# A change to a kernel

A Trainium2 kernel in raw Bass. Each change is traced through the code before it is run; then its result is given, and at the end why.

## The inputs

From the reference program:

~~~python
kernel_name = 'mk_gnn_preln_d4_gnn_r32_650ca6'
~~~

The reference program's inputs, by name, type and shape:

~~~text
x: float32 [3125, 128]
src: int32 [100000]
dst: int32 [100000]
L0_gnn_W1: float32 [128, 256]
L0_gnn_b1: float32 [256]
L0_gnn_W2: float32 [256, 128]
L0_gnn_b2: float32 [128]
L0_gnn_eps: float32 []
L1_gnn_W1: float32 [128, 128]
L1_gnn_b1: float32 [128]
L1_gnn_W2: float32 [128, 128]
L1_gnn_b2: float32 [128]
L2_gnn_W1: float32 [4, 128, 128]
L2_gnn_b1: float32 [4, 128]
L2_gnn_W2: float32 [4, 128, 128]
L2_gnn_b2: float32 [4, 128]
L2_gnn_gamma: float32 [4, 128]
L2_gnn_beta: float32 [4, 128]
L3_gnn_l1_w: float32 [3, 128, 128]
L3_gnn_l1_b: float32 [3, 128]
L3_gnn_bn_gamma: float32 [384]
L3_gnn_bn_beta: float32 [384]
L3_gnn_l2_w: float32 [3, 384, 128]
L3_gnn_l2_b: float32 [3, 128]
L3_gnn_fp_w: float32 [384, 128]
L3_gnn_fp_b: float32 [128]
~~~

## The kernel

This version passes the check below. Parts that the changes do not touch are left out, as marked.

~~~python
from contextlib import ExitStack
import concourse.bass as bass
from concourse import mybir
F32 = mybir.dt.float32
BF16 = mybir.dt.bfloat16
F16 = mybir.dt.float16
I32 = mybir.dt.int32
ALU = mybir.AluOpType
ACT = mybir.ActivationFunctionType
AX = mybir.AxisListType
P = 128
CH = 128
GC = 2
# ... lines 14 to 18 left out
GW = 20
# ... lines 20 to 38 left out
def build(nc, a, out):
    N, D = a["x"].shape
    E = a["src"].shape[0]
    assert D == P
    PN = divisor(N, P)
# ... lines 44 to 46 left out
    BT = 5
    HT = (NT - 1) // 2
    G = -(-E // GE)
    G = -(-G // (2 * HG)) * 2 * HG
# ... lines 51 to 53 left out
    NCH = G * GC
# ... lines 55 to 58 left out
    KWS = [NTP + r * NT for r in RESTS]
# ... lines 60 to 64 left out
    PD = PN + 1
# ... lines 66 to 72 left out
    HC = HG * GC
    assert (2 * HC) % RING == 0 and HC >= RING + HG and HC % 2 == 0 and NCH % 2 == 0
    LAYERS = a["L2_gnn_W1"].shape[0]
    FW = P + 2
# ... lines 77 to 79 left out
    SPANS, j0 = [], 0
# ... lines 81 to 85 left out
    NC = len(SPANS)
    SPANS3, j0 = [], 0
# ... lines 88 to 94 left out
    with ctx:
# ... lines 96 to 101 left out
        RW = KR * GE
        OHW = -(-KWP // 64) * 64
        IOW = sum(KWS[:3]) + P
        SRW = max(RW, HC * P // 2)
        FTW = (STEPS + 1) * 16
        ADJ = sb("ADJ", [P, NT, AW], BF16)
        HPb = sb("HPb", [P, max(NT * 2 * FW + 2048, RING * OHW + 2 * HC * P + NT * GW, 8 * RW, 60 * P)], BF16)[:, :]
        XRf = sb("XRf", [P, max(NT * P, RW + SRW + sum(KWS[:2]) // 2 + 8 + P // 2 + GW * NT // 2 + FTW)], F32)[:, :]
        Zf = sb("Zf", [P, max(NT * P, 3 * NCH + (NCH + HC) // 2, 25 * P)], F32)[:, :]
        HP = HPb[:, 0:NT * 2 * FW].bitcast(F16).rearrange("p (t q f) -> p t q f", t=NT, q=2)
# ... lines 112 to 122 left out
        STW = sb("STW", [P, 4 * P], F32)
# ... lines 124 to 144 left out
        DI = small(NT)
        DEG = small(NT)
# ... lines 147 to 149 left out
        RS = small(NT)
        NBI = small(NT)
# ... lines 152 to 208 left out
        XRES = [XRf[:, j * P:(j + 1) * P] for j in range(NT)]
        XRES[0:6] = [Zf[:, j * P:(j + 1) * P] for j in range(6)]
        XRES[6], XRES[7], XRES[15] = (Zf[:, 3 * NCH + k * P:3 * NCH + (k + 1) * P] for k in range(3))
        MOVED = (0, 1, 2, 3, 4, 5, 6, 7, 15)
# ... lines 213 to 220 left out
        HB = Zf[:, 0:NT * P].bitcast(F16).rearrange("p (t q f) -> p t q f", t=NT, q=2)
# ... lines 222 to 228 left out
        di_d, s1_d = (dram(n, [N], F32) for n in ("di_d", "s1_d"))
# ... lines 230 to 234 left out
        s_in, s_w1, s_w, s_x, s_base, s_const, s_pad, s_rows = (sem("s_" + n) for n in
                                                          ("in", "w1", "w", "x", "base", "const", "pad", "rows"))
        s_dve0, s_dve1, s_act1, s_pool0 = (sem(n) for n in ("s_dve0", "s_dve1", "s_act1", "s_pool0"))
# ... lines 238 to 251 left out
        ev = {p: {n: sem(f"{p}_{n}") for n in ("agg red hi hp " + more).split()}
# ... lines 253 to 265 left out
        s_dout, s_dib, s_inv = sem("s_dout"), sem("s_dib"), sem("s_inv")
        s_dt, s_home = sem("s_dt"), sem("s_home")
# ... lines 268 to 281 left out
        def program(role, e):
# ... lines 283 to 298 left out
            if act:
# ... lines 300 to 309 left out
                e.dma_start(B_L0[:, :], a["L0_gnn_b1"].rearrange("(k p) -> p k", p=P),
                            allow_slow_non_contiguous=True).then_inc(s_w, 16)
                for q, n in enumerate(("b1", "b2", "gamma", "beta")):
                    e.dma_start(B_L2[:, q, :], a["L2_gnn_" + n].rearrange("l p -> p l"),
                                allow_slow_non_contiguous=True).then_inc(s_w, 16)
                for q, n in enumerate(("l1_b", "bn_gamma", "bn_beta", "l2_b")):
                    v = a["L3_gnn_" + n]
                    v = v.rearrange("q p -> p q") if len(v.shape) == 2 else v.rearrange("(q p) -> p q", p=P)
                    e.dma_start(B_L3[:, q, :], v, allow_slow_non_contiguous=True).then_inc(s_w, 16)
# ... lines 319 to 427 left out
            if sp:
                e.wait_ge(s_in, 16 * n_in)
                e.wait_ge(s_pad, 3)
                e.dma_start(base_d[0:G].rearrange("(k q) -> q k", k=KR),
                            dst_i[0:QG, :].rearrange("p (k e) -> p k e", k=KR)[:, :, 0],
                            allow_slow_non_contiguous=True).then_inc(s_base, 16)
                e.dma_start(base_d[G:G + 1].rearrange("(o n) -> o n", o=1), FL[0:1, 3:4]).then_inc(s_base, 16)
                e.wait_ge(s_base, 32)
                e.dma_start(ST[0:QG, 1, 0:KR].bitcast(I32), base_d[1:G + 1].rearrange("(k q) -> q k", k=KR),
                            allow_slow_non_contiguous=True).then_inc(s_base, 16)
# ... lines 438 to 440 left out
                e.dma_start(XS[0:PN], a["x"].rearrange("(t p) f -> p t f", p=PN)).then_inc(s_x, 16)
# ... lines 442 to 529 left out
        def first_norm(role, e, line, xs):
# ... lines 531 to 559 left out
            def low(tiles):
                for j in tiles:
                    e.wait_ge(E0["hi"], 2 * j + 3)
                    e.tensor_tensor(PIECES[j][0:PN, 1, :], ZSLOT[j % 6][0:PN], PIECES[j][0:PN, 0, :], ALU.subtract)\
                     .then_inc(E0["hp"], 1)
            def root():
                e.wait_ge(stats, 1)
                e.activation(SDV[0:PN], var, ACT.Sqrt, bias=EPSC[0:PN]).then_inc(sd, 1)
            def high(tiles):
                for j in tiles:
# ... lines 570 to 572 left out
                    if j >= 6:
                        e.wait_ge(E0["hp"], j - 4)
                    e.activation(PIECES[j][0:PN, 0, :], xs[0:PN, j, :], ACT.Relu, bias=NBI[0:PN, j:j + 1],
                                 scale=RS[0:PN, j:j + 1]).then_inc(E0["hi"], 1)
                    e.activation(ZSLOT[j % 6][0:PN], xs[0:PN, j, :], ACT.Relu, bias=NBI[0:PN, j:j + 1],
                                 scale=RS[0:PN, j:j + 1]).then_inc(E0["hi"], 1)
            return statistics, moments, scales, low, root, high
        def quick_build(role, e, after):
# ... lines 581 to 587 left out
            if role == "dve":
# ... lines 589 to 642 left out
                def part_a():
                    e.wait_ge(s_rowc, 6)
                    line(e.tensor_copy(PTH[:, 0:NCH], PT))
                    line(e.memset(PTH[:, NCH:NCH + HC], 0.0))
# ... lines 647 to 678 left out
            if role == "sp":
                def part_a():
# ... lines 681 to 688 left out
                    e.dma_start(col(flag_d), TMP[0:NT, 0:1], allow_slow_non_contiguous=True).then_inc(s_base, 16)
# ... lines 690 to 694 left out
            if role == "pe":
                def step(i, q):
# ... lines 697 to 710 left out
                def part_a():
                    with e.Fori(0, QS) as i:
                        step(i, 0)
                    with e.Fori(QS, PART_B) as i:
                        step(i, 1)
                def part_b():
                    with e.Fori(PART_B, 2 * QS) as i:
                        step(i, 1)
                    for q in range(2, KR):
                        with e.Fori(q * QS, (q + 1) * QS) as i:
                            step(i, q)
            if role == "act":
# ... lines 723 to 753 left out
                def part_b():
                    load_bases(PART_B - 1, 2)
                    e.wait_ge(s_x, 16)
# ... lines 757 to 765 left out
        def general_build(role, e):
# ... lines 767 to 774 left out
            if role == "dve":
# ... lines 776 to 780 left out
                e.wait_ge(s_x, 16)
# ... lines 782 to 788 left out
                def one_hots(w, c, k):
                    e.wait_ge(s_gox, w * NCH + c + 1)
# ... lines 791 to 794 left out
                for w in line.loop(GWN, 3):
                    line.sync()
                    e.wait_ge(s_goh, w * 2 * NCH + 2)
# ... lines 798 to 800 left out
                    with e.Fori(0, NCH // 2) as c:
                        for k in range(2):
                            one_hots(w, c * 2 + k, k)
                    e.wait_ge(s_gox, w * NCH + NCH + 2)
                    e.wait_ge(s_glo, w * 16 + 16)
                    acc = ACC[0:PD].rearrange("p (d t) -> p t d", t=NT)
                    hi = ADJ[0:PD, :, bass.ds(w * GW, GW)]
                    line(e.tensor_copy(hi, acc))
                    line.sync()
                    line(e.tensor_tensor(LOB[0:PD], acc, hi, ALU.subtract))
                line.sync()
            if role == "pe":
                def product(w, c, k, first, last):
                    e.wait_ge(s_goh, (w * NCH + c + 1) * 2 + 2)
                    e.matmul(ACC, OHG[k], OHK[k][:, 0:KV], start=first, stop=last,
                             skip_group_check=True).then_inc(s_gox, 1)
                with e.Fori(0, GWN) as w:
                    e.wait_ge(s_gline, w * 3 + 6)
                    product(w, 0, 0, True, False)
                    with e.Fori(0, NCH // 2 - 1) as c:
                        for k in range(2):
                            product(w, c * 2 + 1 + k, 1 - k, False, False)
                    product(w, NCH - 1, 1, False, True)
# ... lines 824 to 857 left out
        def layers(role, e, general, line):
            pe, act, dve, pool, sp = (role == r for r in ("pe", "act", "dve", "pool", "sp"))
            done = lambda s, n: e.wait_ge(s, n + 1)
            if pool:
                def home():
                    done(ev["L0"]["agg"], NC)
                    done(ev["L1a"]["hp"], NC)
                    for j in MOVED:
                        e.tensor_copy(XR[0:PN, j, :], XRES[j][0:PN]).then_inc(s_home, 1)
# ... lines 867 to 874 left out
            if dve:
# ... lines 876 to 881 left out
                n = SPANS[0][1]
# ... lines 883 to 888 left out
            def block(b):
                t = slice(b * BT, (b + 1) * BT) if isinstance(b, int) else bass.ds(b * BT, BT)
                return Zn[0:PN, t, :], HP[0:PN, t, 0, 0:P], HP[0:PN, t, 1, 0:P]
            ONE_SUM = ("L1a", "L2")
            def high_part(ph, b, z=None):
                zb, hi, lo = block(b)
                e.activation(hi, zb if z is None else z, ACT.Copy, scale=1.0 if ph in ONE_SUM else 1 / LOW)\
                 .then_inc(ev[ph]["hi"], 1)
            def low_part(ph, b, n, z=None):
                done(ev[ph]["hi"], n)
                zb, hi, lo = block(b)
                e.scalar_tensor_tensor(out=lo, in0=hi, scalar=-1.0 if ph in ONE_SUM else -LOW,
                                       in1=zb if z is None else z, op0=ALU.mult, op1=ALU.add)\
                 .then_inc(ev[ph]["hp"], 1)
            def tile_of(X, j):
                return X[0:PN, bass.ds(j, 1), :].rearrange("p o f -> p (o f)")
            def span(v, c):
                j0, n = SPANS[c]
                return v[:, j0 * PN:(j0 + n) * PN]
            def first_of(v, c, spans=SPANS):
                return v[:, 0:spans[c][1] * PN]
            def rows_of(v, c, spans=SPANS):
                n = spans[c][1]
                return v[0:PN, 0:n * P].rearrange("p (t f) -> p t f", f=P)
            def tiles_of(c, spans=SPANS):
                j0, n = spans[c]
                return range(j0, j0 + n)
            def sums(g, c, bank=0):
                return [first_of(PS[:, bank + 2 * (g % 2) + q, :], c) for q in range(2)]
            def each(v, c, spans=SPANS):
                j0, n = spans[c]
                return v[0:PN, j0:j0 + n].rearrange("p (t o) -> p t o", o=1).broadcast_to([PN, n, P])
            def sum_tiles(E_, H, c, accs, turned, group, before, spans=SPANS):
# ... lines 922 to 933 left out
                if general:
# ... lines 935 to 943 left out
                    e.sem_inc(E_["agg"], 1)
                else:
                    mm.then_inc(E_["agg"], 1)
            def turn_back(E_, c, off=0):
                done(E_["red"], c + 1)
                done(E_["x"], off + c)
                for m in range(SPANS[c][1]):
                    mm = e.transpose(PS[0:PN, 6, m * P:(m + 1) * P], GAT[:, m * PN:(m + 1) * PN], IDF[:, :])
                mm.then_inc(E_["tr"], 1)
            def di(j):
                return DI[0:PN, bass.ds(j, 1)]
            def z_of(j):
                return Zf[0:PN, bass.ds(j * P, P)]
            first_tile = {j0: c for c, (j0, n) in enumerate(SPANS)}
            E0 = ev["L0"]
            E1, E1b, E2 = ev["L1a"], ev["L1b"], ev["L2"]
            s_stat1, s_sd1, s_rs1 = s_ln[1]
# ... lines 961 to 966 stand in the diff
                    e.wait_ge(s_xg, 16)
                    statistics(range(NT))
                    moments()
                    scales()
                    low(range(NT))
                if act:
                    e.wait_ge(s_xg, 16)
                    root()
                    high(range(NT))
            if sp:
                if not general:
# ... lines 978 to 989 stand in the diff
                    e.dma_start(DT[0:NT, 0:nt * PN], deg_d[:, cols]).then_inc(s_dt, 16)
                    e.wait_ge(s_dt, k + 32)
                    if general:
                        done(E0["dg"], DG * c + 1)
# ... lines 994 to 1013 stand in the diff
                    line(e.tensor_scalar(z, z, 0.0, None, ALU.max))
                    line.sync()
                    e.tensor_reduce(MX[0:PN, ts], z, AX.X, ALU.max, negate=True).then_inc(E0["z"], 1)
                    if c == 0:
# ... lines 1018 to 1023 stand in the diff
                    line.sync()
                    for j in tiles_of(c):
# ... lines 1026 to 1032 stand in the diff
                    line(e.tensor_scalar(DIL[0:PN, ts], DI[0:PN, ts], LOW, None, ALU.mult))
                    line.sync()
                    line(e.tensor_tensor(RS[0:PN, ts], RS[0:PN, ts], DIL[0:PN, ts], ALU.mult))
                    line.sync()
                    line(e.scalar_tensor_tensor(out=NBI[0:PN, ts], in0=MV[0:PN, ts, 0], scalar=-1.0, in1=RS[0:PN, ts],
                                                op0=ALU.mult, op1=ALU.mult))
                    line.sync()
                    e.sem_inc(s_rs1, 1)
                    done(E0["ex"], j0 + nt)
                    for m, j in enumerate(tiles_of(c)):
                        line(e.tensor_scalar(z[:, m, :], XRES[j][0:PN], RS[0:PN, j:j + 1], NBI[0:PN, j:j + 1],
                                             ALU.mult, ALU.add))
                    line.sync()
# ... lines 1046 to 1057 stand in the diff
                    done(E0["zt"], n)
                    done(E0["d1"], 2 * c)
                    e.activation(first_of(GAT, c), first_of(ZT, c), ACT.Copy, scale=EPS0).then_inc(E0["ez"], 1)
                    for m in range(2):
                        done(E0["d1"], 2 * c + m + 1)
                        if m == 0:
# ... lines 1064 to 1069 stand in the diff
                                     accum_out=SE[0:PN, j:j + 1]).then_inc(E0["ex"], 1)
                        done(E0["ex"], j + 1)
                    e.wait_ge(s_stat1, n)
                    line(e.activation(SDV[0:PN, ts], MV[0:PN, ts, 1], ACT.Sqrt, bias=EPSC[0:PN]))
# ... lines 1074 to 1083 stand in the diff
                    done(E0["red"], c + 1)
                    done(E0["rg"], 2 * c + m)
                    e.matmul(first_of(HIDP, c), WB[:, m * P:(m + 1) * P], first_of(GAT, c), start=True, stop=True)\
                     .then_inc(E0["d1"], 1)
                def outputs0(c, m):
                    done(E0["rg"], 2 * c + m + 1)
                    if m == 0:
                        done(E0["z"], c)
                    for k in range(SPANS[c][1]):
                        mm = e.matmul(OUTP[0:PN, k * P:(k + 1) * P], HID[:, k * PN:(k + 1) * PN],
# ... lines 1094 to 1107 stand in the diff
                        for q in range(2):
                            mm = e.matmul(ZT[:, k * PN:(k + 1) * PN], PIECES[j][0:PN, q, :], IDB[0:PN, 0:PN],
# ... lines 1110 to 1118 stand in the diff
                        mm.then_inc(E0["dg"], 1)
                e.wait_ge(s_w, 16 * N_CONST)
                for c, (j0, nt) in enumerate(SPANS):
                    if c < 2:
                        e.wait_ge(s_adj, 1 + 2 * c)
                    if c >= 2:
                        done(E0["red"], c - 1)
                    acc = first_of(ACC0[c % 2], c)
                    for t in range(NT):
# ... lines 1128 to 1138 stand in the diff
                    if general:
                        for j in range(j0, j0 + nt):
                            for t in range(NT):
                                remainder_landed(0, j * NT + t + 1)
                                for q in range(2):
                                    mm = e.matmul(acc[:, (j - j0) * PN:(j - j0 + 1) * PN], PIECES[t][0:PN, q, :],
                                                  LOT[0:PN, 0:PN], start=False, stop=True, skip_group_check=True)
                                mm.then_inc(s_lom, 1)
                        e.wait_ge(s_lom, (j0 + nt) * NT + 1)
                        e.sem_inc(E0["agg"], 1)
                    else:
                        mm.then_inc(E0["agg"], 1)
# ... lines 1151 to 1161 stand in the diff
                e.wait_ge(s_inv, 1)
                line(e.tensor_copy(INVC, PS[:, 7, 0:1]))
                line.sync()
# ... lines 1165 to 1171 stand in the diff
                    done(E1["agg"], n)
                    done(E1["d1"], n - 1)
                    e.scalar_tensor_tensor(out=first_of(GAT, c), in0=sums(c, c)[0], scalar=1 / LOW,
                                           in1=first_of(DIB, c), op0=ALU.mult, op1=ALU.mult).then_inc(E1["red"], 1)
                    done(E1["d2"], n)
                    done(E1b["hi"], n - 1)
# ... lines 1178 to 1183 stand in the diff
                    for j in tiles_of(c):
                        xj = tile_of(XR, j)
# ... lines 1186 to 1192 stand in the diff
                    done(E1["d1"], n)
                    done(E1["d2"], n - 1)
# ... lines 1195 to 1200 stand in the diff
                def hidden(c):
                    done(E1["red"], c + 1)
                    e.matmul(first_of(PS[:, 4, :], c), WL1[:, 0], first_of(GAT, c), start=True, stop=True)\
                     .then_inc(E1["d1"], 1)
                def outputs(c):
                    done(E1["rg"], c + 1)
                    done(E1["z"], c)
                    for m in range(SPANS[c][1]):
                        mm = e.matmul(PS[0:PN, 5, m * P:(m + 1) * P], HID[:, m * PN:(m + 1) * PN], WL1[:, 1],
                                      start=True, stop=True)
                    mm.then_inc(E1["d2"], 1)
                e.wait_ge(s_sc[2], 1)
                e.matmul(PS[:, 7, 0:1], INV[0:1, :], ONEC[0:1, :], start=True, stop=True).then_inc(s_inv, 1)
                for c in range(NC):
                    def before(t):
# ... lines 1216 to 1222 stand in the diff
                            outputs(c - 1)
                    if c >= 2:
                        done(E1["red"], c - 1)
                    elif c == 0:
                        done(E0["red"], NC - 1)
                    acc = sums(c, c)[0]
                    sum_tiles(E1, HP, c, (acc, acc), False, 1, before)
            if dve:
                e.wait_ge(s_inv, 2)
                for c in range(NC):
                    n = c + 1
                    j0, nt = SPANS[c]
                    ts = slice(j0, j0 + nt)
# ... lines 1236 to 1240 left out
                    for m, j in enumerate(tiles_of(c)):
                        xj = tile_of(XR, j)
                        line(e.scalar_tensor_tensor(out=xj, in0=PS[0:PN, 6, m * P:(m + 1) * P], scalar=DI[0:PN, j:j + 1],
# ... lines 1244 to 1246 left out
                    for j in tiles_of(c):
                        line(stats_of(j))
                    line.sync()
                    for j in tiles_of(c):
# ... lines 1251 to 1254 left out
                    line(e.reciprocal(RS[0:PN, ts], SDV[0:PN, ts]))
                    line.sync()
                    line(e.tensor_scalar(RS[0:PN, ts], RS[0:PN, ts], LOW, None, ALU.mult))
                    line.sync()
                    line(e.scalar_tensor_tensor(out=NBI[0:PN, ts], in0=MV[0:PN, ts, 0], scalar=-1.0, in1=RS[0:PN, ts],
# ... lines 1260 to 1262 left out
                    z = rows_of(HIDN, c)
                    for m, j in enumerate(tiles_of(c)):
                        line(e.tensor_scalar(z[:, m, :], tile_of(XR, j), RS[0:PN, j:j + 1], NBI[0:PN, j:j + 1],
# ... lines 1266 to 1268 left out
                    e.scalar_tensor_tensor(out=HP[0:PN, ts, 1, 0:P], in0=z, scalar=0.0, in1=HP[0:PN, ts, 0, 0:P],
                                           op0=ALU.max, op1=ALU.subtract).then_inc(s_hp2, 1)
            if act:
                e.wait_ge(s_inv, 2)
                for c in range(NC):
                    n = c + 1
                    j0, nt = SPANS[c]
                    ts = slice(j0, j0 + nt)
                    done(E1b["agg"], n)
                    done(E1b["red"], n - 1)
                    e.activation(first_of(LOS, c), sums(NC + c, c)[1], ACT.Copy, scale=INVL).then_inc(E1b["lo"], 1)
                    e.wait_ge(s_stat, n)
                    e.activation(SDV[0:PN, ts], MV[0:PN, ts, 1], ACT.Sqrt, bias=EPSC[0:PN]).then_inc(s_sd, 1)
                    e.wait_ge(s_rs, n)
                    for j in tiles_of(c):
                        e.activation(HP[0:PN, j, 0, 0:P], tile_of(XR, j), ACT.Relu, bias=NBI[0:PN, j:j + 1],
                                     scale=RS[0:PN, j:j + 1]).then_inc(s_hi2, 1)
            if pe:
                for c in range(NC):
                    def before(t):
# ... lines 1289 to 1292 left out
                        if c == 0 and t in first_tile:
                            done(E1b["hp"], first_tile[t] + 1)
# ... lines 1295 to 1298 left out
                    else:
                        done(E1["red"], NC - 1 + c)
                    sum_tiles(E1b, HB, c, sums(NC + c, c), False, 2, before)
            if sp:
# ... lines 1303 to 1306 left out
                def rows_out(v, x):
                    e.dma_start(v.rearrange("(t p) -> p t", p=PN), x[0:PN], allow_slow_non_contiguous=True)\
                     .then_inc(s_dout, 16)
                def row_piece(v, r):
                    e.dma_start(ROWP[0:PN], bcast(v[r * PIECE:(r + 1) * PIECE], PN)).then_inc(s_dout, 16)
                done(E0["d2"], NC)
# ... lines 1313 to 1315 left out
                row_piece(di_d, 0)
# ... lines 1317 to 1319 left out
                for r in range(1, NB):
                    e.wait_ge(s_dout, 17 * (r + 1))
                    row_piece(di_d, r)
# ... lines 1323 to 1327 left out
                e.wait_ge(s_dout, 102)
                rows_out(s1_d, DEG)
            def bias2(q, l):
                return B_L2[:, q, bass.ds(l, 1)]
            def zc_of(j):
                return Zf[:, bass.ds(j * PN, PN)]
            def turned_block(b):
                return RB[b % 2][0:PN, 0:BT * P].rearrange("p (t f) -> p t f", f=P)
            if dve:
                absolute(e, line, SDV[:, 0:LAYERS], B_L2[:, Q_GA, :])
                absolute(e, line, RS[:, 0:LAYERS], B_L2[:, Q_BE, :])
                line.sync()
                line(e.scalar_tensor_tensor(out=SDV[:, 0:LAYERS], in0=SDV[:, 0:LAYERS], scalar=N ** 0.5,
                                            in1=RS[:, 0:LAYERS], op0=ALU.mult, op1=ALU.add))
# ... lines 1342 to 1344 left out
                line(e.reciprocal(RS[:, 0:LAYERS], SDV[:, 0:LAYERS]))
# ... lines 1346 to 1350 left out
            def row_sum(r, t):
                if t == 0:
                    e.wait_ge(s_dout, 33 + 17 * r)
                line(e.tensor_tensor_reduce(out=JUNK[0:PN], in0=ADJ[0:PN, t, r * PIECE:(r + 1) * PIECE],
                                            in1=ROWP[0:PN], scale=1.0, scalar=0.0, op0=ALU.mult,
                                            op1=ALU.add, accum_out=SUMS[0:PN, t, r:r + 1]))
                line.sync()
                if t == NT - 1:
                    if general:
                        rest_of_row_sums(3 + LAYERS, r)
                    if r < NB - 1:
                        e.sem_inc(s_dout, 1)
# ... lines 1363 to 1409 left out
            def rest_of_row_sums(group, r):
                for j in line.loop(BT, 3 * NT):
                    for t in line.loop(NT, 3):
                        line.sync()
                        remainder_landed(group, (r * BT + j) * NT + t + 1)
                        line(e.tensor_tensor(STW[0:PN, 0:PN], LOT[0:PN, 0:PN], ROWP[0:PN, bass.ds(j * PN, PN)], ALU.mult))
                        line.sync()
                        line(e.tensor_reduce(STW[0:PN, PN:PN + 1], STW[0:PN, 0:PN], AX.X, ALU.add))
                        line.sync()
                        to = SUMS[0:PN, bass.ds(t, 1), r]
                        line(e.tensor_tensor(to, to, STW[0:PN, PN:PN + 1], ALU.add))
                        line.sync()
                        e.sem_inc(s_lom, 1)
            def close_row_sums():
                line.sync()
                line(e.tensor_reduce(DEG[0:PN], SUMS[0:PN], AX.X, ALU.add))
                line.sync()
                line(e.tensor_tensor(DEG[0:PN], DEG[0:PN], DI[0:PN], ALU.mult))
                line.sync()
                e.sem_inc(s_dout, 1)
            def layer2(l, last):
                base = l * NC
                if dve:
                    if isinstance(l, int) and l == 0:
                        e.wait_ge(s_hp2, NC)
                    else:
                        done(E2["hp"], l * NB)
                    settle()
                    for c in range(NC):
                        n = base + c + 1
                        done(E2["d2"], n)
                        e.tensor_scalar(span(Zf, c), first_of(P2, c), bias2(Q_B2, l), None, ALU.add)\
                         .then_inc(E2["z"], 1)
                        done(E2["z"], n)
                        line(e.bn_stats(STATS[:, 0, c, :], span(Zf, c)))
# ... lines 1445 to 1460 left out
                    if not last:
                        up = RS[:, bass.ds(l, 1)]
# ... lines 1463 to 1472 left out
                if act:
                    for c in range(NC):
                        n = base + c + 1
                        done(E2["agg"], n)
                        done(E2["d1"], n - 1)
                        e.activation(first_of(STW, c), first_of(AG[c % 2], c), ACT.Copy, scale=CF)\
                         .then_inc(E2["red"], 1)
                        done(E2["d1"], n)
                        done(E2["d2"], n - 1)
                        settle()
                        e.activation(first_of(HID, c), first_of(P1, c), ACT.Relu, bias=bias2(Q_B1, l))\
                         .then_inc(E2["rg"], 1)
                    e.wait_ge(s_bn["var"], l + 1)
                    e.activation(BNS, BNM[:, 1:2], ACT.Sqrt, bias=EPSC).then_inc(s_bn["sd"], 1)
                    e.wait_ge(s_bn["ab"], l + 1)
                    def relu(b):
                        zb = Zf[:, b * BT * PN:(b + 1) * BT * PN]
                        e.activation(zb, zb, ACT.Relu, bias=BNB[:, 0:1], scale=BNA[:, 0:1]).then_inc(s_bn["rel"], 1)
# ... lines 1491 to 1504 left out
            def sum_span(l, c, before):
# ... lines 1506 to 1508 left out
                sum_tiles(E2, HP, c, (acc, acc), False, 3 + l, before)
# ... lines 1510 to 1516 left out
            def next_span(l):
                def before(t):
                    if t % BT == 0:
                        if t // BT + 1 < NB:
                            turn_block(l, t // BT + 1)
                        done(E2["hp"], l * NB + t // BT + 1)
                return before
            def rest_of_layer(l):
                def hidden(c):
                    done(E2["red"], l * NC + c + 1)
                    e.matmul(first_of(P1, c), WB[:, 0:P], first_of(STW, c), start=True, stop=True)\
                     .then_inc(E2["d1"], 1)
                def outputs(c):
                    done(E2["rg"], l * NC + c + 1)
                    done(E2["z"], l * NC + c)
                    e.matmul(first_of(P2, c), WB[:, P:2 * P], first_of(HID, c), start=True, stop=True)\
                     .then_inc(E2["d2"], 1)
# ... lines 1534 to 1550 left out
                e.wait_ge(E2["d2"], (l + 1) * NC + 1)
# ... lines 1552 to 1562 left out
            RSU, NBU = MX, SE
            RB3 = [PS[:, 0:2, :].rearrange("p b c -> p (b c)"), PS[:, 2:4, :].rearrange("p b c -> p (b c)")]
            MINE3 = BT - 1
            def third_norm():
                def low(b):
# ... lines 1568 to 1575 left out
                    ts = slice(b * BT, (b + 1) * BT)
                    e.scalar_tensor_tensor(out=HP[0:PN, ts, 1, 0:P], in0=zb, scalar=0.0, in1=HP[0:PN, ts, 0, 0:P],
                                           op0=ALU.max, op1=ALU.subtract).then_inc(E3["hp"], 1)
                for b in range(NB):
                    ts = slice(b * BT, (b + 1) * BT)
# ... lines 1581 to 1584 left out
                    e.sem_inc(E2["hp"], 1)
# ... lines 1586 to 1609 left out
            def third_high(b):
                ts = slice(b * BT, (b + 1) * BT)
                e.wait_ge(s_stat3, b + 1)
                e.activation(SDV[0:PN, ts], MV[0:PN, ts, 1], ACT.Sqrt, bias=EPSC[0:PN]).then_inc(s_sd3, 1)
# ... lines 1614 to 1618 left out
                for m in range(BT):
                    j = b * BT + m
                    e.activation(HP[0:PN, j, 0, 0:P], tile_of(XR, j), ACT.Relu, bias=NBI[0:PN, j:j + 1],
                                 scale=RS[0:PN, j:j + 1]).then_inc(E3["hi"], 1)
                if b:
                    done(E3["hp"], b)
                for m in range(MINE3):
                    j = b * BT + m
                    e.activation(GZ[0:PN, m * P:(m + 1) * P], tile_of(XR, j), ACT.Relu, bias=NBI[0:PN, j:j + 1],
                                 scale=RS[0:PN, j:j + 1]).then_inc(s_z3, 1)
# ... lines 1629 to 1696 left out
            VA, BR, CA = HPf[:, 9 * P:15 * P], HPf[:, 15 * P:18 * P], HPf[:, 21 * P:23 * P]
# ... lines 1698 to 1702 left out
            if sp:
                done(E2["d2"], NC * LAYERS)
                e.wait_ge(s_dout, 118)
# ... lines 1706 to 1757 left out
            if dve:
                for c in range(NC + 1):
# ... lines 1760 to 1791 left out
                    e.scalar_tensor_tensor(out=HB[0:PN, j0:j0 + nt, 1, :], in0=HB[0:PN, j0:j0 + nt, 0, :], scalar=-LOW,
                                           in1=z, op0=ALU.mult, op1=ALU.add).then_inc(E3b["hp"], 1)
# ... lines 1794 to 1800 left out
            if act:
                for c in range(NC + 1):
# ... lines 1803 to 1816 left out
                    for m, j in enumerate(tiles_of(k, SPANS3)):
                        e.activation(HID[0:PN, m * P:(m + 1) * P], tile_of(XR, j), ACT.Relu, bias=NBU[0:PN, j:j + 1],
                                     scale=RSU[0:PN, j:j + 1]).then_inc(E3["ht"], 1)
                    row()
                    done(E3["z"], n)
                    e.activation(HB[0:PN, j0:j0 + nt, 0, :], rows_of(HIDN, k, SPANS3), ACT.Copy, scale=1 / LOW)\
                     .then_inc(E3b["hi"], 1)
# ... lines 1824 to 1915 left out
                                done(E3b["hp"], first_tile3[t] + 1)
# ... lines 1917 to 1921 left out
            if act:
                def join(c):
                    done(E3b["agg"], c + 1)
                    done(E3b["y"], c)
                    e.activation(first_of(GAT, c), sums(c, c, 4)[1], ACT.Copy, scale=1 / LOW).then_inc(E3b["lo"], 1)
                join(0)
                join(1)
                for j in range(3):
                    e.wait_ge(s_vt, j + 1)
                    line(e.copy(L2T[:, j].rearrange("p g n -> p (g n)"), PS[:, prep[j], 0:3 * P]))
                    line(e.activation(BBR[:, j * P:(j + 1) * P], IDF[:, :], ACT.Identity,
                                      bias=B_L3[:, R_B2, j:j + 1], scale=0.0))
# ... lines 1934 to 1944 left out
                e.activation(SDV[:, 0:3], MV[:, 0:3, 1], ACT.Sqrt, bias=EPSC).then_inc(s_bn["sd"], 1)
                e.wait_ge(s_bn["ab"], LAYERS + 1)
            if dve:
# ... lines 1948 to 1979 left out
                def scaled():
# ... lines 1981 to 1984 left out
                    scale = CA[:, 0:P].rearrange("p (o n) -> p o n", o=1).broadcast_to([P, 2, P])
# ... lines 1986 to 2039 left out
            if act:
# ... lines 2041 to 2046 left out
                def high(j, k, n):
                    e.wait_ge(s_vd, n + 2)
                    e.activation(HB[0:PN, bass.ds(j, 1), 0, :].rearrange("p o f -> p (o f)"),
                                 S3[k % 2][0:PN, 2 * P:3 * P], ACT.Copy, scale=di(j)).then_inc(Ec["hi"], 1)
# ... lines 2051 to 2068 left out
            if dve:
# ... lines 2070 to 2075 left out
                def post(j, k, n):
# ... lines 2077 to 2086 left out
                    hi, lo = (HB[0:PN, bass.ds(j, 1), q, :].rearrange("p o f -> p (o f)") for q in range(2))
                    e.scalar_tensor_tensor(out=lo, in0=hi, scalar=-LOW, in1=ZS[0:PN], op0=ALU.mult, op1=ALU.add)\
                     .then_inc(Ec["hp"], 1)
# ... lines 2090 to 2096 left out
            if sp:
                all_stored()
                for c, (j0, nt) in enumerate(SPANS):
                    done(Ec["x"], c)
                    e.dma_start(rows_of(HID, c), q1_d[j0:j0 + nt].rearrange("t p f -> p t f")).then_inc(s_q1l, 16)
                for c, (j0, nt) in enumerate(SPANS):
                    done(Ed["x"], NC + c + 1)
                    e.dma_start(out[j0 * PN:(j0 + nt) * PN].rearrange("(t p) f -> p t f", p=PN),
                                rows_of(O3[c % 2], c)).then_inc((s_q1, s_q1b)[c % 2], 16)
                for k in range(2):
                    out_landed(k, (NC + 1 - k) // 2)
            if dve:
                for c in range(NC):
# ... lines 2110 to 2125 left out
                    e.scalar_tensor_tensor(out=HP[0:PN, j0:j0 + nt, 1, 0:P], in0=HP[0:PN, j0:j0 + nt, 0, 0:P],
                                           scalar=-LOW, in1=z, op0=ALU.mult, op1=ALU.add).then_inc(Ed["hp"], 1)
# ... lines 2128 to 2143 left out
            if act:
                e.wait_ge(s_inv, 4)
                all_stored()
                for c in range(NC):
# ... lines 2148 to 2151 left out
                    e.activation(first_of(LOS, c), sums(c, c)[1], ACT.Copy, scale=1 / LOW).then_inc(Ec["lo"], 1)
                    done(Ec["z"], n)
                    e.activation(HP[0:PN, j0:j0 + nt, 0, 0:P], rows_of(HIDN, c), ACT.Copy, scale=1 / LOW)\
                     .then_inc(Ed["hi"], 1)
                for c in range(NC):
# ... lines 2157 to 2159 left out
                    e.activation(first_of(LOS, c), sums(NC + c, c)[1], ACT.Copy, scale=INVL).then_inc(Ed["lo"], 1)
# ... lines 2161 to 2176 left out
                            done(Ed["hp"], first_tile[t] + 1)
# ... lines 2178 to 2222 left out
~~~

## The check

Each version is built for the chip and then run in the instruction-level simulator with its race detector on. The run must end, and the outputs must be finite and agree with the reference within bounds. A version can fail by a data race, a semaphore race, a deadlock, NaN or inf, wrong values, a read of memory that it has not written, or a refusal by the build. The simulator fills memory that was never written with NaN and refuses most reads of bytes that still belong to an earlier tile. The race detector takes semaphore waits and drains, with what follows from them, as order. Queue order serves between TensorE's matmuls and transposes, except in the row-tile case below; on another engine it does not order a compute instruction's write after an earlier compute instruction's read, whatever the distance. It also counts as data races, when nothing orders them, two engines on one PSUM bank and 32-partition quadrant, reads included; two matmuls from different row tiles of one tiling mode into one bank and quadrant; and two Pool instructions in which different Q7 cores both read or both write the same 16 partitions, the cores being counted from each operand's start partition. A wait on an engine's compute instruction covers its earlier compute instructions. Most reads of SBUF or PSUM bytes last written under another tensor's name are refused, padding included.

## Change 1, to the kernel above

~~~diff
--- before.py
+++ after.py
@@ -961,6 +961,8 @@
             ACC0 = [PS[:, 1, :], PS[:, 0, :]]
             ZT, HIDP, OUTP, DEGP = (PS[:, b, :] for b in (2, 3, 5, 6))
             DG = 2 if general else 1
+            def degree_landed(c, p):
+                return 16 * ((1 + DG) * c + max(0, c - 1) + 2 + p)
             if general:
                 statistics, moments, scales, low, root, high = first_norm(role, e, line, XIN)
                 if dve:
@@ -978,12 +980,14 @@
                     e.wait_ge(s_add, G + 2 * HG)
                     e.wait_ge(s_mv, G + 2)
                 xt = a["x"].rearrange("(t p) f -> p t f", p=PN)
-                for v, j0, n in ((Zf, 0, 6), (Zf[:, 3 * NCH:], 6, 2), (XRf[:, 8 * P:], 8, 7),
-                                 (Zf[:, 3 * NCH + 2 * P:], 15, 1), (XRf[:, 16 * P:], 16, 9)):
-                    e.dma_start(v[0:PN, 0:n * P].rearrange("p (t f) -> p t f", f=P), xt[:, j0:j0 + n, :]).then_inc(s_x, 16)
+                def di_out(c, s):
+                    j0, nt = SPANS[c]
+                    e.wait_ge(s_rs1, c + 1)
+                    e.dma_start(di_d[j0 * PN:(j0 + nt) * PN].rearrange("(t p) -> p t", p=PN), DI[0:PN, j0:j0 + nt],
+                                allow_slow_non_contiguous=True).then_inc(s, 16)
                 for c, (j0, nt) in enumerate(SPANS):
                     cols = slice(j0 * PN, (j0 + nt) * PN)
-                    k = 16 * (2 + (DG - 1)) * c
+                    k = degree_landed(c, 0) - 32
                     e.dma_start(deg_d[:, cols].rearrange("(o t) d -> o t d", o=1), ADJ[PN:PD, :, cols]).then_inc(s_dt, 16)
                     e.wait_ge(s_dt, k + 16)
                     done(E0["dg"], DG * c)
@@ -994,20 +998,28 @@
                         e.dma_start(DT[0:NT, 0:nt * PN],
                                     lo_d[PN:PD, :, cols].rearrange("o t d -> (o t) d")).then_inc(s_dt, 16)
                         e.wait_ge(s_dt, k + 48)
+                    if c == 0:
+                        for v, j, n in ((Zf, 0, 6), (Zf[:, 3 * NCH:], 6, 2), (XRf[:, 8 * P:], 8, 7),
+                                        (Zf[:, 3 * NCH + 2 * P:], 15, 1), (XRf[:, 16 * P:], 16, 9)):
+                            e.dma_start(v[0:PN, 0:n * P].rearrange("p (t f) -> p t f", f=P), xt[:, j:j + n, :])\
+                             .then_inc(s_x, 16)
+                    else:
+                        di_out(c - 1, s_dt)
+                        e.wait_ge(s_dt, k + 16 * (2 + DG))
             if dve:
                 e.wait_ge(s_w, 16 * N_CONST)
                 line(e.memset(CF, 1 / LOW))
-                for c, (j0, nt) in enumerate(SPANS):
-                    n = c + 1
-                    ts = slice(j0, j0 + nt)
-                    done(E0["agg"], n)
-                    done(E0["ez"], n)
+                def gathered(c):
+                    done(E0["agg"], c + 1)
+                    done(E0["ez"], c + 1)
                     e.tensor_tensor(first_of(GAT, c), first_of(ACC0[c % 2], c), first_of(GAT, c), ALU.add)\
                      .then_inc(E0["red"], 1)
-                    done(E0["dg"], DG * n)
-                    line(e.tensor_scalar(DEG[0:PN, ts], DEGP[0:PN, ts], 1.0, None, ALU.add))
-                    done(E0["d2"], n)
+                def answered(c):
+                    j0, nt = SPANS[c]
+                    ts = slice(j0, j0 + nt)
                     z = rows_of(STW, c)
+                    done(E0["d2"], c + 1)
+                    done(E1["hp"], c)
                     line(e.tensor_tensor(z, rows_of(OUTP, c), BB[0:PN].rearrange("p (o f) -> p o f", o=1)
                                          .broadcast_to([PN, nt, P]), ALU.add))
                     line.sync()
@@ -1018,6 +1030,8 @@
                         e.wait_ge(s_x, 96)
                     for m, j in enumerate(tiles_of(c)):
                         line(e.tensor_tensor(XRES[j][0:PN], XRES[j][0:PN], z[:, m, :], ALU.add))
+                    done(E0["dg"], DG * (c + 1))
+                    line(e.tensor_scalar(DEG[0:PN, ts], DEGP[0:PN, ts], 1.0, None, ALU.add))
                     line.sync()
                     for j in tiles_of(c):
                         line(e.bn_stats(LNS[0:PN, j, :], XRES[j][0:PN]))
@@ -1026,7 +1040,11 @@
                         line(e.bn_aggr(MV[0:PN, j, :], LNS[0:PN, j, :]))
                     line.sync()
                     e.sem_inc(s_stat1, 1)
-                    e.wait_ge(s_sd1, n)
+                def normed(c):
+                    j0, nt = SPANS[c]
+                    ts = slice(j0, j0 + nt)
+                    z = rows_of(STW, c)
+                    e.wait_ge(s_sd1, c + 1)
                     line(e.reciprocal(RS[0:PN, ts], SDV[0:PN, ts]))
                     line(e.reciprocal(DI[0:PN, ts], TMP[0:PN, ts]))
                     line.sync()
@@ -1046,12 +1064,23 @@
                     done(E1["hi"], j0 + nt)
                     e.scalar_tensor_tensor(out=HP[0:PN, ts, 1, 0:P], in0=z, scalar=0.0, in1=HP[0:PN, ts, 0, 0:P],
                                            op0=ALU.max, op1=ALU.subtract).then_inc(E1["hp"], 1)
+                for c in range(NC):
+                    gathered(c)
+                    if c:
+                        normed(c - 1)
+                    answered(c)
+                normed(NC - 1)
                 e.sem_inc(s_dout, 1)
                 e.wait_ge(s_soft, 1)
                 line(e.tensor_tensor(TMP[0:PN], MX[0:PN], SE[0:PN], ALU.subtract))
                 line.sync()
             if act:
                 e.wait_ge(s_w, 16 * N_CONST)
+                def high_parts(c):
+                    e.wait_ge(s_rs1, c + 1)
+                    for j in tiles_of(c):
+                        e.activation(HP[0:PN, j, 0, 0:P], XRES[j][0:PN], ACT.Relu, bias=NBI[0:PN, j:j + 1],
+                                     scale=RS[0:PN, j:j + 1]).then_inc(E1["hi"], 1)
                 for c, (j0, nt) in enumerate(SPANS):
                     n = c + 1
                     ts = slice(j0, j0 + nt)
@@ -1064,6 +1093,8 @@
                             done(E0["d2"], c)
                         e.activation(first_of(HID, c), first_of(HIDP, c), ACT.Relu, bias=B_L0[:, m:m + 1], scale=1 / LOW)\
                          .then_inc(E0["rg"], 1)
+                    if c:
+                        high_parts(c - 1)
                     done(E0["z"], n)
                     for m, j in enumerate(tiles_of(c)):
                         e.activation(EXPD[0:PN], rows_of(STW, c)[:, m, :], ACT.Exp, bias=MX[0:PN, j:j + 1],
@@ -1074,10 +1105,7 @@
                     line(e.activation(TMP[0:PN, ts], DEG[0:PN, ts], ACT.Sqrt))
                     line.sync()
                     e.sem_inc(s_sd1, 1)
-                    e.wait_ge(s_rs1, n)
-                    for j in tiles_of(c):
-                        e.activation(HP[0:PN, j, 0, 0:P], XRES[j][0:PN], ACT.Relu, bias=NBI[0:PN, j:j + 1],
-                                     scale=RS[0:PN, j:j + 1]).then_inc(E1["hi"], 1)
+                high_parts(NC - 1)
                 e.activation(SE[0:PN], SE[0:PN], ACT.Ln).then_inc(s_soft, 1)
             if pe:
                 def hidden0(c, m):
@@ -1094,14 +1122,15 @@
                                       WB[:, (2 + m) * P:(3 + m) * P], start=(m + k == 0), stop=(m == 1), skip_group_check=True)
                     if m == 1:
                         mm.then_inc(E0["d2"], 1)
-                def dense0(c, t):
-                    if t == 4:
+                def dense0(c, step):
+                    if step == 1:
                         hidden0(c, 0)
-                    if t == 9:
+                    if step == 2:
                         outputs0(c, 0)
                         hidden0(c, 1)
-                    if t == 15:
+                    if step == 3:
                         outputs0(c, 1)
+                        degrees(c)
                 def turned_z(c):
                     done(E0["ez"], c)
                     for k, j in enumerate(tiles_of(c)):
@@ -1110,9 +1139,10 @@
                                           start=(q == 0), stop=(q == 1))
                     mm.then_inc(E0["zt"], 1)
                 def degrees(c):
-                    done(E0["z"], c)
+                    if c:
+                        e.wait_ge(s_stat1, c)
                     for p in range(DG):
-                        e.wait_ge(s_dt, 16 * ((1 + DG) * c + 2 + p))
+                        e.wait_ge(s_dt, degree_landed(c, p))
                         for k, j in enumerate(tiles_of(c)):
                             mm = e.matmul(DEGP[0:PN, j:j + 1], DT[0:NT, k * PN:(k + 1) * PN], ONEB[0:NT], start=(p + k == 0),
                                           stop=(p == DG - 1), skip_group_check=True)
@@ -1128,11 +1158,9 @@
                         if c == 0:
                             done(E0["hp"], t + 1)
                         else:
-                            dense0(c - 1, t)
+                            dense0(c - 1, {3: 1, 7: 2, 12: 3}.get(t))
                         if t == 20:
                             turned_z(c)
-                        if t == 22:
-                            degrees(c)
                         for q in range(2):
                             mm = e.matmul(acc, PIECES[t][0:PN, q, :], ADJ[0:PN, t, j0 * PN:(j0 + nt) * PN],
                                           start=(t + q == 0), stop=(t + q == NT), skip_group_check=general)
@@ -1151,11 +1179,14 @@
             s_stat, s_sd, s_hi2, s_rs, s_hp2 = s_ln[2]
             DIB, HIDN = LOS, STW
             if sp:
-                e.wait_ge(s_dout, 1)
-                e.dma_start(di_d.rearrange("(t p) -> p t", p=PN), DI[0:PN], allow_slow_non_contiguous=True)\
-                 .then_inc(s_dout, 16)
-                e.wait_ge(s_dout, 17)
                 for c, (j0, nt) in enumerate(SPANS):
+                    if c == 0:
+                        done(E0["agg"], NC)
+                        done(E0["dg"], DG * NC)
+                    if c == 1:
+                        e.wait_ge(s_dout, 1)
+                        di_out(NC - 1, s_dout)
+                        e.wait_ge(s_dout, 17)
                     done(E1["red"], c)
                     e.dma_start(first_of(DIB, c), bcast(di_d[j0 * PN:(j0 + nt) * PN])).then_inc(s_dib, 16)
             if dve:
@@ -1165,7 +1196,6 @@
                 line(e.tensor_scalar(INVL, INVC, 1 / LOW, None, ALU.mult))
                 line.sync()
                 e.sem_inc(s_inv, 1)
-                e.wait_ge(s_home, len(MOVED))
                 for c in range(NC):
                     n = c + 1
                     e.wait_ge(s_dib, 16 * n)
@@ -1178,6 +1208,8 @@
                     j0, nt = SPANS[c]
                     z = rows_of(HIDN, c)
                     e.tensor_tensor(z, rows_of(PS[:, 5, :], c), each(DI, c), ALU.mult).then_inc(E1["z"], 1)
+                    if c == 0:
+                        e.wait_ge(s_home, len(MOVED))
                     done(E1b["hi"], n)
                     e.scalar_tensor_tensor(out=HB[0:PN, j0:j0 + nt, 1, :], in0=HB[0:PN, j0:j0 + nt, 0, :], scalar=-LOW,
                                            in1=z, op0=ALU.mult, op1=ALU.add).then_inc(E1b["hp"], 1)
@@ -1186,7 +1218,6 @@
                         line(e.scalar_tensor_tensor(out=xj, in0=xj, scalar=TMP[0:PN, j:j + 1], in1=WL1[0:PN, 2],
                                                     op0=ALU.add, op1=ALU.add))
             if act:
-                e.wait_ge(s_home, len(MOVED))
                 for c in range(NC):
                     n = c + 1
                     j0, nt = SPANS[c]
@@ -1195,6 +1226,8 @@
                     e.activation(first_of(HID, c), first_of(PS[:, 4, :], c), ACT.Relu, bias=B_L1[:, :])\
                      .then_inc(E1["rg"], 1)
                     done(E1["z"], n)
+                    if c == 0:
+                        e.wait_ge(s_home, len(MOVED))
                     e.activation(HB[0:PN, j0:j0 + nt, 0, :], rows_of(HIDN, c), ACT.Copy, scale=1 / LOW)\
                      .then_inc(E1b["hi"], 1)
             if pe:
@@ -1216,7 +1249,7 @@
                         if c == 0 and t in first_tile:
                             done(E1["hp"], first_tile[t] + 1)
                         if c == 0:
-                            dense0(NC - 1, {2: 4, 5: 9, 8: 15}.get(t))
+                            dense0(NC - 1, {2: 1, 4: 2, 7: 3}.get(t))
                         if c and t == 4:
                             hidden(c - 1)
                         if c and t == 11:
~~~

### Trace

1. Hunks, in order.
- `degree_landed(c, p)` is added as a target for `s_dt`.
- SP: the five x loads (`s_x`) move into c = 0 of the degree loop. `di_out` stores DI to `di_d` span by span, on `s_dt`.
- DVE: the L0 body splits into `gathered`, `answered` and `normed`. It touches GAT, STW, DEG, DEGP (bank 6), XRES, RS, NBI and HP.
- ACT: `high_parts(c - 1)` now runs after the HID activations of span c.
- PE: dense steps move to t = 3, 7, 12. `degrees(c)` moves into step 3 and waits on `s_stat1`.
- SP: the DIB load of span 0 is released by agg and dg; the last `di_out` uses `s_dout`.
- DVE and ACT: the `s_home` wait moves to just before the first HB write.
- PE: the last dense steps in L1a move to t = 2, 4, 7.

2. `s_dt` arithmetic. Each span adds 16 for the ADJ row and 16·DG for DT; each span from 1 on adds 16 for `di_out`. With DG = 1, k = 16·(2c + max(0, c-1)).
- c = 0: k = 0, waits 16 and 32, total 32.
- c = 1: k = 32, waits 48 and 64, then `di_out(0)` and a wait for k + 48 = 80.
- c = 2: k = 80, waits 96 and 112, then 128.
- c = 6: k = 16·17 = 272, and six earlier spans give 6·32 + 5·16 = 272.

With DG = 2, c = 1 gives k = 48, the low part waits for 96, and `di_out` waits for k + 64 = 112; k for c = 2 is 16·7 = 112. The counts agree.

3. Could `di_out` satisfy a PE wait in place of a DT load? PE waits for k + 32 + 16p. SP issues `di_out` only after its own wait for k + 32 (general: k + 48). Each DMA on `s_dt` is waited to its full count before the next is issued, so the Trainium skill's warning on the DMA page about two DMAs in flight on one semaphore has no case here.

4. Does DT get overwritten early? SP keeps `done(E0["dg"], DG * c)` before the load of span c. Degrees of span c-1 are finished by then.

5. Bank 6. PE `degrees(c)` once waited on z and now has `e.wait_ge(s_stat1, c)`. DVE reads DEGP in `answered(c-1)` after `done(E0["dg"], DG * c)`, then `line.sync()`, statistics, more syncs, and `e.sem_inc(s_stat1, 1)`. Count c therefore covers reads of spans 0 to c-1. Span 0 has no earlier reader. A start flag clears written bits only; earlier columns have been read already. No collision arises.

6. Is there a cycle among DVE, ACT, PE and SP? Take c = 1.
- DVE `gathered(1)` needs agg and ez. PE aggregates span 1 with dense steps of span 0 at t = 3, 7, 12, and `turned_z(1)` at t = 20.
- `degrees(0)` at t = 12 needs `s_dt` 32, which SP reaches in span 0 without DVE.
- `answered(0)` supplies z and `s_stat1`; ACT forms exp and `s_sd1`, then ez(1) after `done(E0["d1"], 2)`.
- `normed(0)` needs `s_sd1` 1, increments `s_rs1`, then waits for hi. ACT produces hi only after both HID activations of span 1.
- Those need `hidden0(1, 0)` and `hidden0(1, 1)` in PE span 2 at t = 3 and 7. They need red of `gathered(1)`, already issued, and `outputs0(1, 0)` needs z of `answered(0)`, also earlier.
- PE enters span 2 on red of span 0.

Nothing in that chain waits for `normed(0)` to finish. It closes.

7. A middle trip, c = 3: `degrees(3)` in PE span 4 needs `s_stat1` 3 (`answered(2)`) and DT of span 3. SP reaches DT of span 3 after `di_out(1)`, needing `s_rs1` 2 from `normed(1)`, which precedes `answered(2)`. `answered(3)` waits for dg after that. No circle forms.

8. Last trip. PE in L1a waits at t = 0 for hp of span 0, then runs steps at 2, 4 and 7. `degrees(NC-1)` needs `answered(NC-2)`, earlier than `gathered(NC-1)`. The spans' first tiles up to t = 7 are early ones whose hp comes before `answered(NC-1)`: each span fits a 512-column bank, hence at most four 128-feature tiles, and short final spans start far later. `answered(NC-1)` gets its d2 and dg at t = 7, and `normed(NC-1)` then supplies the last hp.

9. STW reuse: does `answered(c)` overwrite z while it is still read? `normed(c-1)` waits `done(E0["ex"], ...)` for ACT's reads before rewriting z, and `answered(c)` has `done(E1["hp"], c)`, which waits for the final read. `gathered(c)` touches only GAT, whose PE readers are covered by ACT's d1 wait before ez.

10. ACT inputs. `high_parts(c)` reads XRES, RS and NBI after `s_rs1` c+1; DVE syncs before that increment. DEG is written before the sync preceding `s_stat1`, so ACT's Sqrt sees it. EXPD and SE keep their order on ACT.

11. x loads. They are now issued later, and `e.wait_ge(s_x, 96)` still precedes XRES use; 16 + 5·16 = 96. Destinations keep the earlier SP gates. In the general path the k + 48 wait needs dg from `degrees(0)` with p = 0, which does not depend on x, so no deadlock there.

12. `di_d` and DIB. Spans 0 to NC-2 landed in the degree loop. At c = 1 SP waits `s_dout` 1, stores span NC-1, and waits for 1 + 16 = 17, the count later targets expect. The first DIB load reads only span 0. Does its earlier write to LOS meet a live alias? It waits for all agg and all dg, which closes aggregation and DT readers. The definition of LOS is left out, so overlap with EXPD or another live buffer cannot be settled from the printed lines.

13. Home move. HB lies over Zf, where moved XRES tiles sit. DVE and ACT both wait `s_home` at c = 0 before their first HB access, and DVE's later XR update follows too. Before it they write GAT, HID and STW: GAT's last L0 reader is covered by d2 in `answered(NC-1)`, HID's by E1 d1 on the in-order PE queue, STW's by the last ex and DVE's E1 work. Pool starts home only after hp NC, so after every XRES read in L0.

14. Forecast: counts, cross-engine order and bank use all close. The riskiest new access is the early DIB write into LOS, closed as far as printed by `done(E0["agg"], NC)` and `done(E0["dg"], DG * NC)`. The version is expected to pass, with the hidden LOS alias as the remaining doubt.

Verdict before the run: it passes the check (chance of passing: 82 in 100).

### Result

The version passed the check. It also gave the right result on a Trainium2 chip.

## Why change 1 passed

A near version failed with a data race:

~~~text
RaceCondition: Single-core race (core 0)
WRITE(STW) without proper synchronization with prior op READ(STW) which is DVE instruction #1401, but this WRITE is only synchronized with DVE instructions through #1400.
Prior Instruction I-30207 : DVE TensorScalarPtr wait:S[L1a_hi]>=5 out=[dt.float16@HPb_set+130:[[8548, 125], [260, 4], [1, 128]]] in=[dt.float32@STW_set:[[512, 125], [1, 512]], 0, dt.float16@HPb_set:[[8548, 125], [260, 4], [1, 128]]] op0=AluOpType.max reverse0=False op1=AluOpType.subtract reverse1=False apply_transpose=False is_tensor_scalar_addr=False is_scalar_tensor_tensor=True is_tensor_tensor_scan=False negate_second_output=False  update:S[L1a_hp]++1
[cut]
~~~

From that version to this one:

~~~diff
--- before.py
+++ after.py
@@ -1020,4 +1020,5 @@
                     z = rows_of(STW, c)
                     done(E0["d2"], c + 1)
+                    done(E1["hp"], c)
                     line(e.tensor_tensor(z, rows_of(OUTP, c), BB[0:PN].rearrange("p (o f) -> p o f", o=1)
                                          .broadcast_to([PN, nt, P]), ALU.add))
~~~

The place most easily broken is STW across the new order: `gathered(c)`, `normed(c - 1)`, `answered(c)`. The last instruction of `normed(c - 1)` reads z in STW and increments `E1["hp"]`. The first tensor write of `answered(c)` overwrites z.

In the earlier kernel the red increment of a span came after the previous span's hp instruction. So the wait `done(E0["d2"], n)`, fed through red, the hidden product and the outputs, also covered that read. Now red is issued before `normed(c - 1)`, so `done(E0["d2"], c + 1)` no longer reaches it. `done(E1["hp"], c)` does: `done` adds 1, so at c = 1 it waits for 2, the hp of span 0.

The near version lacks exactly that line. Its message names the prior read as the DVE instruction with `wait:S[L1a_hi]>=5` and `update:S[L1a_hp]++1`, #1401, which fits span 0 with four tiles. The STW write was ordered only through #1400, likely the last one covered by `line.sync()`. The writer's own id is not printed; by the differing line it is likely the add in `answered(1)`.

The deciding rule comes from the check: queue order outside TensorE does not order a compute instruction's write after an earlier compute instruction's read. Whether the near version would go wrong on a chip was not run. `degree_landed` matches the `s_dt` counts.

The trace in hindsight. The forecast was right. Step 9 decided it: it quotes `done(E1["hp"], c)` as the wait for the final read of z, though it does not see that moving red ahead of `normed` is what made the line necessary. Step 9 also says "`gathered(c)` touches only GAT"; it reads ACC0 as well, ordered by agg. Step 13 says STW is covered "by the last ex and DVE's E1 work"; the last ex does not cover the final hp read, but DVE's `line.sync()` after the `s_soft` wait does, and so does `done(E1["agg"], n)`, since PE waits for every span's hp before that sum completes. Step 14 names the DIB write as riskiest, while the near run points to STW. Step 12 rested on the left-out definition of LOS; the pass shows no alias fault there in the case run. The `s_dt` counts 272 and 112 recount correctly.

To carry over. When a software pipeline moves a semaphore-raising instruction ahead of a buffer's last read on the same engine, check that a wait or an explicit drain still orders the buffer's next write after that read, because the old chain through the moved increment no longer covers it.
